# A change to a kernel

A Trainium2 kernel in Tile for eight cores. Each change is traced through the code before it is run; then its result is given, and at the end why.

## The inputs

From the reference program:

~~~python
kernel_name = 'mk_vit_tower_d1_tok_img512_r4_c966cf'
~~~

The reference program's inputs, by name, type and shape, before any split over the cores:

~~~text
x: bfloat16 [64, 3, 224, 224]
L0_tok_W: bfloat16 [128, 2352]
L0_tok_b: bfloat16 [128]
L0_tok_class_token: bfloat16 [1, 128]
L0_tok_pos_embed: bfloat16 [65, 128]
L0_attn_Wq: bfloat16 [128, 128]
L0_attn_bq: bfloat16 [128]
L0_attn_Wk: bfloat16 [128, 128]
L0_attn_bk: bfloat16 [128]
L0_attn_Wv: bfloat16 [128, 128]
L0_attn_bv: bfloat16 [128]
L0_attn_Wo: bfloat16 [128, 128]
L0_attn_bo: bfloat16 [128]
L0_ffn_ln_scale: bfloat16 [128]
L0_ffn_ln_bias: bfloat16 [128]
L0_ffn_shared_in_w: bfloat16 [512, 128]
L0_ffn_shared_out_w: bfloat16 [128, 256]
L0_ffn_shared_out_b: bfloat16 [128]
L0_ffn_expert_in_w: bfloat16 [512, 128]
L0_ffn_expert_out_weight: bfloat16 [8, 128, 256]
L0_ffn_expert_out_bias: bfloat16 [8, 128]
L0_ffn_group_gate_w: bfloat16 [2, 128]
L0_ffn_expert_gate_w: bfloat16 [8, 128]
L0_ffn_group_bias: bfloat16 [2]
L0_ffn_expert_bias: bfloat16 [8]
~~~

## The kernel

This version passes the check below. Lines that stand in the diff are not repeated here, as marked.

~~~python
from concourse import mybir
import concourse.bass as bass
BF = mybir.dt.bfloat16
F32 = mybir.dt.float32
ALU = mybir.AluOpType
ACT = mybir.ActivationFunctionType
AX = mybir.AxisListType
LN_EPS = 1e-5
NI = 4
NW = 2
SEQ = 65
L = NI * SEQ
NP = NI * 64
H = NI // 2
def input_shard_spec():
    return {"x": (("core_a", "core_b", "hbm"), None, None, None)}
def kernel(tc, ins, outs):
    nc = tc.nc
    x = ins["x"]
    out = outs[0]
    V, S, G, T = nc.vector, nc.scalar, nc.gpsimd, nc.tensor
    with tc.sbuf_pool(name="const", bufs=1) as cp, \
            tc.sbuf_pool(name="work", bufs=2) as wp, \
# ... lines 24 to 37 stand in the diff
                with tc.tile_critical(name=f"loadx{w}{hf}", done={(sem, 16 * 3 * H): [xt[w][hf]]}):
                    for j in range(H):
                        for c in range(3):
                            nc.sync.dma_start(
                                out=xt[w][hf][64 * hf + 14 * c:64 * hf + 14 * (c + 1), j, :].rearrange("p (a b) -> p a b", a=8),
                                in_=x[w * NI + hf * H + j, c].rearrange("(a p e) w -> p a (e w)", a=8, e=2)).then_inc(sem, 16)
        ones = cp.tile([128, 128], BF, name="ones")
        V.memset(ones[:], 1.0)
        wz = cp.tile([128, 512], BF, name="wz")
        V.memset(wz[:].bitcast(F32), 0.0)
        vec = cp.tile([32, 128], BF, name="vec")
        V.memset(vec[:], 0.0)
        V.memset(W[:, 2352:3584].bitcast(F32), 0.0)
        V.memset(W[:, 3584 + 2352:].bitcast(F32), 0.0)
        ident = cp.tile([128, 128], BF, name="ident")
        G.memset(ident[:], 0.0)
        G.affine_select(out=ident[:], in_=ident[:], compare_op=ALU.not_equal, fill=1.0, base=0,
                        pattern=[[-1, 128]], channel_multiplier=1)
        wu = ptok.tile([128, 512], F32, name="wu", tag="tok0")
        for k in range(9):
            T.matmul(wu[:], lhsT=ones[:], rhs=wz[:], start=True, stop=True)
        S.preload_act_table_set("natural_log_exp_and_others")
        onem = cp.tile([128, 128], BF, name="onem")
        V.memset(onem[:], 1.0 / 128)
        onem32 = cp.tile([128, 128], F32, name="onem32")
        V.memset(onem32[:], 1.0 / 128)
        cmat = cp.tile([128, 128], BF, name="cmat")
        V.tensor_sub(cmat[:], ident[:], onem[:])
        cmat32 = cp.tile([128, 128], F32, name="cmat32")
        V.tensor_copy(cmat32[:], cmat[:])
        b16 = cp.tile([128, 8, 16], BF, name="b16")
        G.affine_select(out=b16[:], in_=ones[:].rearrange("p (a b) -> p a b", a=8), compare_op=ALU.is_ge, fill=0.0,
                        base=0, pattern=[[-16, 8], [0, 16]], channel_multiplier=1)
        G.affine_select(out=b16[:], in_=b16[:], compare_op=ALU.is_ge, fill=0.0,
                        base=15, pattern=[[16, 8], [0, 16]], channel_multiplier=-1)
        parm = cp.tile([128, 2], F32, name="parm")
        for p in range(2):
            V.reduce_sum(parm[:, p:p + 1], b16[:, p::2, 0], axis=AX.X)
        id64 = cp.tile([128, 64], BF, name="id64")
        V.tensor_add(id64[:], ident[:, 0:64], ident[:, 64:128])
        halfo = cp.tile([128, 2, 65], BF, name="halfo")
        V.memset(halfo[:], 0.0)
        V.memset(halfo[0:64, 0, :], 1.0)
        V.memset(halfo[64:128, 1, :], 1.0)
        oexp = cp.tile([65, 2, 2, 16], BF, name="oexp")
        V.memset(oexp[:], 0.0)
        for p in range(2):
            V.memset(oexp[:, p, p, :], 1.0)
        thr = cp.tile([128, 4, 4], F32, name="thr")
        V.memset(thr[:], -1e-37)
        G.affine_select(out=thr[:], in_=thr[:], compare_op=ALU.is_gt,
                        fill=0.0, base=0, pattern=[[1, 4], [-1, 4]], channel_multiplier=0)
        epsc = cp.tile([128, 3], F32, name="epsc")
        V.memset(epsc[:, 0:1], LN_EPS)
        V.memset(epsc[:, 1:2], LN_EPS * LN_EPS / (1.0 + LN_EPS))
        V.memset(epsc[:, 2:3], 1e-6)
        ones32 = cp.tile([1, 128], F32, name="ones32")
        V.memset(ones32[:], 1.0)
        pe = cp.tile([65, 128], BF, name="pe")
        wqkvo = cp.tile([128, 4, 128], BF, name="wqkvo")
        grow = cp.tile([1, 10], BF, name="grow")
        vec2 = cp.tile([32, 128], BF, name="vec2")
        V.memset(vec2[:], 0.0)
        G.dma_start(out=pe[:], in_=ins["L0_tok_pos_embed"][:, :])
        G.dma_start(out=vec[0:1, :], in_=ins["L0_tok_b"][:].unsqueeze(0))
        G.dma_start(out=vec[1:2, :], in_=ins["L0_tok_class_token"][:, :])
        for r, n in enumerate(["L0_attn_bq", "L0_attn_bk", "L0_attn_bv", "L0_attn_bo"]):
            G.dma_start(out=vec[2 + r:3 + r, :], in_=ins[n][:].unsqueeze(0))
        for r, n in enumerate(["L0_attn_Wq", "L0_attn_Wk", "L0_attn_Wv", "L0_attn_Wo"]):
            G.dma_start(out=wqkvo[:, r, :], in_=ins[n][:, :])
        for r, n in enumerate(["L0_ffn_ln_scale", "L0_ffn_ln_bias"]):
            G.dma_start(out=vec2[r:r + 1, :], in_=ins[n][:].unsqueeze(0))
        G.dma_start(out=vec2[2:4, :], in_=ins["L0_ffn_group_gate_w"][:, :])
        G.dma_start(out=vec2[4:12, :], in_=ins["L0_ffn_expert_gate_w"][:, :])
        G.dma_start(out=grow[:, 0:2], in_=ins["L0_ffn_group_bias"][:].unsqueeze(0))
        G.dma_start(out=grow[:, 2:10], in_=ins["L0_ffn_expert_bias"][:].unsqueeze(0))
        vex = [cp.tile([65, 2, NI, 4, 2, 16], BF, name=f"vex{w}") for w in range(NW)]
        for w in range(NW):
            V.memset(vex[w][:].rearrange("s p i r a d -> s (p i r a d)").bitcast(F32), 0.0)
        win = cp.tile([128, 2, 4, 128], BF, name="win")
        nc.sync.dma_start(out=win[:, 1], in_=ins["L0_ffn_expert_in_w"].rearrange("(a p) c -> p a c", p=128))
        nc.sync.dma_start(out=win[:, 0], in_=ins["L0_ffn_shared_in_w"].rearrange("(a p) c -> p a c", p=128))
        wex = cp.tile([128, 8, 256], BF, name="wex")
        nc.sync.dma_start(out=wex[:], in_=ins["L0_ffn_expert_out_weight"].rearrange("e c k -> c e k"))
        wso = cp.tile([128, 256], BF, name="wso")
        nc.sync.dma_start(out=wso[:], in_=ins["L0_ffn_shared_out_w"][:, :])
        eb = cp.tile([9, 128], BF, name="eb")
        G.dma_start(out=eb[0:8, :], in_=ins["L0_ffn_expert_out_bias"][:, :])
        G.dma_start(out=eb[8:9, :], in_=ins["L0_ffn_shared_out_b"][:].unsqueeze(0))
        hT = [cp.tile([128, NI, SEQ], F32, name=f"hT{w}") for w in range(NW)]
        hb = [cp.tile([128, NI, SEQ], BF, name=f"hb{w}") for w in range(NW)]
        hcb = [cp.tile([128, NI, SEQ], F32, name=f"hcb{w}") for w in range(NW)]
        hc2 = [cp.tile([128, NP + (NI * NW if w == NW - 1 else 0)], F32, name=f"hc2{w}") for w in range(NW)]
        h2 = [cp.tile([128, NP + (NI * NW if w == NW - 1 else 0)], BF, name=f"h2{w}") for w in range(NW)]
        qcm = cp.tile([128, 8], BF, name="qcm")
        cnt = []
        for w in range(NW):
            c_ = cp.tile([128, 3, 9], BF, name=f"cnt{w}")
            V.memset(c_[:, :, 8:9], 1.0)
            cnt.append(c_)
        mine = cp.tile([128, 5, 128], BF, name="mine")
        V.memset(mine[:, 4, :], 0.0)
        every = cp.tile([128, 8, 5, 128], BF, name="every")
        with tc.manual_schedule(engines={mybir.EngineType.PE}):
            V.tensor_copy(W[:, 3584:3584 + 2352], W[:, 0:2352])
# ... lines 143 to 150 stand in the diff
                    S.copy(WT[:, g * 8:(g + 1) * 8, :], pt[:])
                else:
                    V.tensor_copy(WT[:, g * 8:(g + 1) * 8, :], pt[:])
            def tokens(w, chunk):
                tps = [ptok.tile([128, H, 64], F32, name=f"tok{hf}", tag=f"tok{hf}") for hf in range(2)]
                xv = [xt[w][hf][64 * hf:64 * hf + 42].rearrange("p i (a e x j) -> p i a e x j", a=8, e=2, x=8) for hf in range(2)]
                for s in range(56):
                    for hf in range(2):
                        T.matmul(tps[hf][:].rearrange("p i (a x) -> p i a x", a=8), lhsT=WT[64 * hf:64 * hf + 42, s, :],
                                 rhs=xv[hf][:, :, :, s // 28, :, s % 28], start=s == 0, stop=s == 55)
                    if (s + 1) % chunk == 0 and s != 55:
                        yield
                tokens_out(w, tps)
                yield
            def tokens_out(w, tps):
                for dst in (hb[w], hT[w]):
# ... lines 167 to 172 stand in the diff
            T.transpose(pv[:, 0:32], vec[:, :], ident[0:32, 0:32])
            colf = cp.tile([128, 32], F32, name="colf")
            V.tensor_copy(colf[:], pv[:, 0:32])
            pv2 = sml([128, 66], BF, "pv2")
            T.transpose(pv2[:, 0:65], pe[:, :], ident[0:65, 0:65])
            peT = cp.tile([128, 65], BF, name="peT")
            V.tensor_copy(peT[:], pv2[:, 0:65])
            ccol = cp.tile([128, 1], F32, name="ccol")
            V.tensor_mul(ccol[:], colf[:, 1:2], peT[:, 0:1])
            for w in range(NW):
                V.tensor_copy(hb[w][:, :, 0], ccol[:].broadcast_to([128, NI]))
                G.tensor_copy(hT[w][:, :, 0], ccol[:].broadcast_to([128, NI]))
            next(tokA)
            wT = cp.tile([128, 4, 128], BF, name="wT")
            pt = sml([128, 4, 128], BF, "ptq")
            for r in range(4):
                T.transpose(pt[:, r, :], wqkvo[:, r, :], ident[:])
            S.copy(wT[:], pt[:, 0:4, :])
            def prep():
                bvb = cp.tile([128, 2], BF, name="bvb")
                V.tensor_copy(bvb[:, 0:1], colf[:, 4:5])
                pb = sml([128, 16], F32, "pb")
                T.matmul(pb[:, 0:1], lhsT=wT[:, 3, :], rhs=bvb[:, 0:1], start=True, stop=True)
                V.tensor_add(bo2[:], pb[:, 0:1], colf[:, 5:6])
                wm = cp.tile([128, 1], F32, name="wm")
                V.reduce_sum(wm[:], wT[:, 3, :], axis=AX.X)
                V.tensor_scalar_mul(wm[:], wm[:], -1.0 / 128)
                wc = cp.tile([128, 128], F32, name="wc")
                V.tensor_scalar_add(wc[:], wT[:, 3, :], wm[:])
                V.tensor_copy(woc[:, 0, :], wc[:])
                V.tensor_sub(woc[:, 1, :], wc[:], woc[:, 0, :])
                yield
                cb = sml([128, 16], F32, "cb")
                T.matmul(cb[:, 0:1], lhsT=cmat32[:], rhs=bo2[:], start=True, stop=True)
                V.tensor_copy(cbo[:], cb[:, 0:1])
                yield
                pw = sml([128, 32], BF, "pw")
                T.transpose(pw[:], vec2[:, :], ident[0:32, 0:32])
                V.tensor_copy(col2[:], pw[:])
                V.tensor_scalar_mul(ls2[:], col2[:, 0:1], (1.0 + LN_EPS) ** -0.5)
                V.tensor_scalar_mul(gT32[:], col2[:, 2:12], ls2[:])
                pg = sml([1, 10], F32, "pg")
                T.matmul(pg[:], lhsT=col2[:, 1:2], rhs=col2[:, 2:12], start=True, stop=True)
                V.tensor_add(grow32[:], pg[:], grow[:])
                yield
            bo2 = cp.tile([128, 1], F32, name="bo2")
            woc = cp.tile([128, 2, 128], BF, name="woc")
            cbo = cp.tile([128, 1], F32, name="cbo")
            col2 = cp.tile([128, 32], F32, name="col2")
# ... lines 222 to 320 stand in the diff
                                 start=p == 0, stop=p == 1, tile_position=(0, 32 * r), skip_group_check=True)
                for i in range(NI):
                    for p in range(2):
# ... lines 324 to 344 stand in the diff
                                       in1=hT[w][:, :, 0], op0=ALU.add, op1=ALU.add)
            def ffn(w):
                last = w == NW - 1
# ... lines 348 to 354 stand in the diff
                S.activation(rs2[:], va2[:], ACT.Ln, bias=epsc[:, 1:2])
                e_ = S.activation(rs2[:], rs2[:], ACT.Exp, scale=-0.5)
                if last:
                    with tc.issue_after(e_.ins if hasattr(e_, "ins") else e_):
                        S.preload_act_table_set("exp_and_others")
                V.tensor_mul(rs2[:], hc2[w][:], rs2[:])
                fl = wp.tile([128, M], BF, name="fl")
                V.tensor_scalar(fl[:], rs2[:], ls2[:], col2[:, 1:2], op0=ALU.mult, op1=ALU.add)
                tt = [(slice(0, NP, 2), 128), (slice(1, NP, 2), 128)]
# ... lines 364 to 402 stand in the diff
                V.tensor_tensor(ind[:, :, 1], lgs[:, :, 1], lgs[:, :, 0], ALU.is_gt)
                m1 = wp.tile([128, nt, 2], F32, name="m1")
                V.tensor_reduce(m1[:], ev, axis=AX.X, op=ALU.max)
                ex = wp.tile([128, nt, 2, 4], F32, name="ex")
                V.tensor_sub(ex[:], ev, m1[:].unsqueeze(3).broadcast_to([128, nt, 2, 4]))
                S.activation(ex[:], ex[:], ACT.Exp)
                rank = wp.tile([128, nt * 2, 4], F32, name="rank")
                gm = wp.tile([128, nt * 2, 4, 4], F32, name="gm")
                ec = wp.tile([128, nt * 2, 4], F32, name="ec")
                G.tensor_copy(ec[:].rearrange("p (t g) e -> p t g e", g=2), ev)
                ej = ec[:].unsqueeze(2).broadcast_to([128, nt * 2, 4, 4])
                ei = ec[:].unsqueeze(3).broadcast_to([128, nt * 2, 4, 4])
                G.tensor_sub(gm[:], ej, ei)
                V.tensor_tensor(gm[:], gm[:], thr[:].unsqueeze(1).broadcast_to([128, nt * 2, 4, 4]), ALU.is_gt)
                V.tensor_reduce(rank[:], gm[:], axis=AX.X, op=ALU.add)
                cw = cnt[w]
                indb = ind[:].unsqueeze(3).broadcast_to([128, nt, 2, 4])
                rk4 = rank[:].rearrange("p (t g) e -> p t g e", g=2)
# ... lines 421 to 427 stand in the diff
                d = wp.tile([128, nt], F32, name="d")
                V.scalar_tensor_tensor(out=d[:], in0=zd[:, 0], scalar=1e-8, in1=zd[:, 1], op0=ALU.mult, op1=ALU.add)
# ... lines 430 to 463 stand in the diff
                        T.matmul(f[0:m], lhsT=gg[0][:, kc, sl], rhs=soT[:, kc, :], start=False, stop=False)
                    for e in range(8):
                        T.matmul(f[0:m], lhsT=ident[0:m, 0:m], rhs=prs[t][0:m, e, :], start=False, stop=e == 7)
                    dst = mine[0:m, 4, :] if t == 2 else mine[:, 2 * w + t, :]
                    if t % 2:
                        V.tensor_copy(dst, f[0:m])
                    else:
                        S.copy(dst, f[0:m])
                    yield
            winT = cp.tile([128, 8, 128], BF, name="winT")
# ... lines 474 to 481 stand in the diff
                    V.tensor_scalar_mul(winT[:, 4 * u + 2:4 * u + 4], pt[:, 2:4], 0.5)
# ... lines 483 to 516 stand in the diff
            cc.wait_inc(recv, 16, acquire=[every[:]])
        ov = out.rearrange("(r b) s c -> r b s c", r=8)
        for w in range(NW):
            for i in range(NI):
                b = w * NI + i
                (nc.sync if b % 2 else S).dma_start(
                    out=ov[:, b, 1:65, :].rearrange("r (p e) c -> p r (e c)", e=2),
                    in_=every[32 * i:32 * i + 32, :, 2 * w:2 * w + 2, :].rearrange("p r a c -> p r (a c)"))
        nc.sync.dma_start(out=ov[:, :, 0, :].rearrange("r b c -> b r c"), in_=every[0:8, :, 4, :])
~~~

## The check

Each version is built for the chip and then run in the instruction-level simulator with its race detector on. The run must end, and the outputs must be finite and agree with the reference within bounds. A version can fail by a data race, a semaphore race, a deadlock, NaN or inf, wrong values, a read of memory that it has not written, or a refusal by the build. The simulator fills memory that was never written with NaN and refuses most reads of bytes that still belong to an earlier tile. Tile gives a tile its slot at its first write; tiles of one tag take their slots in the order in which the code first writes them, while other ready work may be reordered; a deadlock over slots is found when the kernel is built.

## Change 1, to the kernel above

~~~diff
--- before.py
+++ after.py
@@ -24,14 +24,14 @@
             tc.psum_pool(name="ptok", bufs=1) as ptok, \
             tc.psum_pool(name="pwa", bufs=3) as pwa, \
             tc.psum_pool(name="pwb", bufs=3) as pwb:
-        cur = [0]
-        def sml(shape, dt, name):
-            return (pwa, pwb)[cur[0]].tile(shape, dt, name=name, tag="m")
+        def sml(shape, dt, name, w=0):
+            return (pwa, pwb)[w].tile(shape, dt, name=name, tag="m")
+        def tk(shape, dt, name, k):
+            return ptok.tile(shape, dt, name=name, tag=f"tok{k}")
         W = cp.tile([128, 128 * 56], BF, name="W")
-        lsem = [tc.alloc_semaphore(f"load{k}") for k in range(5)]
-        with tc.tile_critical(name="loadw", done={(lsem[4], 16): [W]}):
-            nc.sync.dma_start(out=W[:, :2352], in_=ins["L0_tok_W"][:, :]).then_inc(lsem[4], 16)
+        nc.sync.dma_start(out=W[:, :2352], in_=ins["L0_tok_W"][:, :])
         xt = [[cp.tile([128, H, 3584], BF, name=f"xt{w}{hf}") for hf in range(2)] for w in range(NW)]
+        lsem = [tc.alloc_semaphore(f"load{k}") for k in range(4)]
         for w in range(NW):
             for hf in range(2):
                 sem = lsem[2 * w + hf]
@@ -143,8 +143,7 @@
             WT = cp.tile([128, 56, 128], BF, name="WT")
             Wv = W[:].rearrange("p (m s) -> p m s", s=56)
             for g in range(7):
-                cur[0] = g % 2
-                pt = sml([128, 8, 128], BF, "pt")
+                pt = sml([128, 8, 128], BF, "pt", g % 2)
                 for u in range(8):
                     T.transpose(pt[:, u, :], Wv[:, :, g * 8 + u], ident[:])
                 if g % 2:
@@ -167,6 +166,7 @@
                     for hf in range(2):
                         V.scalar_tensor_tensor(out=dst[:, hf * H:(hf + 1) * H, 1:65], in0=tps[hf][:], scalar=colf[:, 0:1],
                                                in1=peT[:, 1:65].unsqueeze(1).broadcast_to([128, H, 64]), op0=ALU.add, op1=ALU.mult)
+            npair = NI // 2
             tokA = tokens(0, 28)
             next(tokA)
             pv = sml([128, 96], BF, "pv")
@@ -222,99 +222,106 @@
             ls2 = cp.tile([128, 1], F32, name="ls2")
             gT32 = cp.tile([128, 10], F32, name="gT32")
             grow32 = cp.tile([1, 10], F32, name="grow32")
+            def flat(t):
+                return t[:].rearrange("p i s -> p (i s)")
             def attention(w):
-                last = w == NW - 1
-                hbf = hb[w][:].rearrange("p i s -> p (i s)")
-                hc = sml([128, L], F32, "hc")
+                hbf = flat(hb[w])
+                hc = sml([128, L], F32, "hc", w)
                 T.matmul(hc[:], lhsT=cmat[:], rhs=hbf, start=True, stop=True)
                 yield
                 sq = wp.tile([128, L], BF, name="sq")
                 S.square(sq[:], hc[:])
-                va = sml([128, L], F32, "va")
+                va = sml([128, L], F32, "va", w)
                 T.matmul(va[:], lhsT=onem[:], rhs=sq[:], start=True, stop=True)
                 yield
                 rstd = wp.tile([128, L], F32, name="rstd")
                 S.activation(rstd[:], va[:], ACT.Ln, bias=epsc[:, 0:1])
                 S.activation(rstd[:], rstd[:], ACT.Exp, scale=-0.5)
                 xn = wp.tile([128, NI, SEQ], BF, name="xn")
-                xnf = xn[:].rearrange("p i s -> p (i s)")
+                xnf = flat(xn)
                 V.tensor_mul(xnf, hc[:], rstd[:])
-                kp = sml([128, L], F32, "kp")
+                kp = sml([128, L], F32, "kp", w)
                 T.matmul(kp[:], lhsT=wT[:, 1, :], rhs=xnf, start=True, stop=True)
+                qp = sml([128, L], F32, "qp", w)
+                T.matmul(qp[:], lhsT=wT[:, 0, :], rhs=xnf, start=True, stop=True)
+                yield
                 kr = wp.tile([128, NI, SEQ], BF, name="kr")
-                krf = kr[:].rearrange("p i s -> p (i s)")
+                krf = flat(kr)
                 V.tensor_scalar(krf, kp[:], colf[:, 3:4], 0.0, op0=ALU.add, op1=ALU.max)
-                qp = sml([128, L], F32, "qp")
-                T.matmul(qp[:], lhsT=wT[:, 0, :], rhs=xnf, start=True, stop=True)
-                qr = wp.tile([128, L], BF, name="qr")
-                S.activation(qr[:], qp[:], ACT.Relu, bias=colf[:, 2:3])
-                yield
-                ks = sml([128, L], F32, "ks")
-                T.matmul(ks[:], lhsT=b16[:].rearrange("p a b -> p (a b)"), rhs=krf, start=True, stop=True)
-                vp = sml([65, NI, 4, 2, 16], F32, "vp")
+                qr = wp.tile([128, NI, SEQ], BF, name="qr")
+                S.activation(flat(qr), qp[:], ACT.Relu, bias=colf[:, 2:3])
+                vp = sml([65, NI, 4, 2, 16], F32, "vp", w)
                 for i in range(NI):
                     T.matmul(vp[:, i].rearrange("p r a d -> p (r a d)"), lhsT=xn[:, i, :], rhs=wT[:, 2, :], start=True, stop=True)
-                yield
-                hcp = sml([128, L], F32, "hcp")
-                T.matmul(hcp[:], lhsT=cmat32[:], rhs=hT[w][:].rearrange("p i s -> p (i s)"), start=True, stop=True)
-                V.tensor_scalar_add(hcb[w][:].rearrange("p i s -> p (i s)"), hcp[:], cbo[:])
-                rk = wp.tile([128, L], F32, name="rk")
-                S.activation(rk[:], ks[:], ACT.Ln, bias=epsc[:, 2:3])
-                S.activation(rk[:], rk[:], ACT.Exp, scale=-1.0)
+                ks = sml([128, L], F32, "ks", w)
+                T.matmul(ks[:], lhsT=b16[:].rearrange("p a b -> p (a b)"), rhs=krf, start=True, stop=True)
+                kq = tk([128, npair, 4, 2], F32, "kq", 0)
+                for i in range(NI):
+                    pr, hf = divmod(i, 2)
+                    T.matmul(kq[64 * hf:64 * hf + 64, pr].rearrange("q r a -> q (r a)"), lhsT=kr[:, i, 1:65], rhs=b16[:, :, 0],
+                             start=True, stop=True)
                 kx = wp.tile([128, 2, NI, SEQ], BF, name="kx")
                 for p in range(2):
                     V.tensor_scalar_mul(kx[:, p].rearrange("p i s -> p (i s)"), krf, parm[:, p:p + 1])
-                q = wp.tile([128, NI, SEQ], BF, name="q")
-                qf = q[:].rearrange("p i s -> p (i s)")
-                V.tensor_mul(qf, qr[:], rk[:])
+                rk = wp.tile([128, NI, SEQ], F32, name="rk")
+                S.activation(flat(rk), ks[:], ACT.Ln, bias=epsc[:, 2:3])
+                S.activation(flat(rk), flat(rk), ACT.Exp, scale=-1.0)
+                rkq = wp.tile([128, npair, 4, 2], F32, name="rkq")
+                V.tensor_scalar_add(rkq[:], kq[:], 1e-6)
+                V.reciprocal(rkq[:], rkq[:])
+                for p in range(2):
+                    S.copy(vex[w][:, p, :, :, p, :], vp[:, :, :, p, :])
+                yield
+                ngs = []
+                for r in range(4):
+                    s1 = tk([128, npair, 2, SEQ], F32, "s1", (r + 1) % 2)
+                    for i in range(NI):
+                        pr, hf = divmod(i, 2)
+                        T.matmul(s1[64 * hf:64 * hf + 64, pr], lhsT=qr[32 * r:32 * r + 32, i, 1:65],
+                                 rhs=kx[32 * r:32 * r + 32, :, i, :], start=True, stop=True)
+                    ngr = wp.tile([128, npair, 2], F32, name=f"ngr{r}")
+                    V.tensor_reduce(ngr[:], s1[:], axis=AX.X, op=ALU.max, negate=True)
+                    ngm = wp.tile([128, npair, 2], BF, name=f"ngm{r}")
+                    V.tensor_mul(ngm[:], ngr[:], rkq[:, :, r, :])
+                    ngs.append(ngm)
+                    if r == 1:
+                        yield
+                yield
                 qx = wp.tile([128, NI, 2, 64], BF, name="qx")
                 for p in range(2):
-                    V.tensor_scalar_mul(qx[:, :, p, :], q[:, :, 1:65], parm[:, p:p + 1])
-                for p in range(2):
-                    V.tensor_copy(vex[w][:, p, :, :, p, :], vp[:, :, :, p, :])
+                    V.scalar_tensor_tensor(out=qx[:, :, p, :], in0=qr[:, :, 1:65], scalar=parm[:, p:p + 1], in1=rk[:, :, 1:65],
+                                           op0=ALU.mult, op1=ALU.mult)
                 if w == 0:
-                    V.tensor_mul(qcm[:], b16[:, :, 0], q[:, 0, 0:1].broadcast_to([128, 8]))
-                npair = NI // 2
-                ngs = []
-                for r in range(4):
-                    s1 = sml([128, npair, 2, SEQ], F32, "s1")
-                    for i in range(NI):
-                        pr, hf = divmod(i, 2)
-                        T.matmul(s1[64 * hf:64 * hf + 64, pr], lhsT=q[32 * r:32 * r + 32, i, 1:65],
-                                 rhs=kx[32 * r:32 * r + 32, :, i, :], start=True, stop=True)
-                    ngm = wp.tile([128, npair, 2], BF, name=f"ngm{r}")
-                    V.tensor_reduce(ngm[:], s1[:], axis=AX.X, op=ALU.max, negate=True)
-                    ngs.append(ngm)
-                yield
-                c1 = sml([8, NI, SEQ], F32, "c1")
+                    qc = wp.tile([128, 1], F32, name="qc")
+                    V.tensor_mul(qc[:], qr[:, 0, 0:1], rk[:, 0, 0:1])
+                    V.tensor_mul(qcm[:], b16[:, :, 0], qc[:].broadcast_to([128, 8]))
+                P = wp.tile([65, 4, 2, NI, SEQ], BF, name="P")
+                c1 = sml([8, NI, SEQ], F32, "c1", w)
                 T.matmul(c1[:].rearrange("h i s -> h (i s)"), lhsT=qcm[:], rhs=krf, start=True, stop=True)
                 ngc = wp.tile([8, NI], BF, name="ngc")
                 V.tensor_reduce(ngc[:], c1[:], axis=AX.X, op=ALU.max, negate=True)
-                P = wp.tile([65, 4, 2, NI, SEQ], BF, name="P")
-                sts = []
                 for r in range(4):
-                    st = sml([65, NI, 2, 64], F32, "st")
-                    sts.append(st)
+                    st = sml([65, NI, 2, 64], F32, "st", w)
                     for i in range(NI):
                         T.matmul(st[:, i], lhsT=kr[32 * r:32 * r + 32, i, :], rhs=qx[32 * r:32 * r + 32, i],
                                  start=i == 0, stop=False, skip_group_check=True)
-                yield
-                for r in range(4):
                     for i in range(NI):
                         pr, a = divmod(i, 2)
-                        T.matmul(sts[r][:, 2 * pr:2 * pr + 2, a, :], lhsT=ngs[r][:, pr, a:a + 1].broadcast_to([128, SEQ]),
+                        T.matmul(st[:, 2 * pr:2 * pr + 2, a, :], lhsT=ngs[r][:, pr, a:a + 1].broadcast_to([128, SEQ]),
                                  rhs=ident[:].rearrange("p (h q) -> p h q", h=2), start=False, stop=i == NI - 1,
                                  skip_group_check=True)
-                    S.activation(P[:, r, :, :, 1:65], sts[r][:].rearrange("s i a q -> s a i q"), ACT.Exp)
-                    yield
-                sc = sml([65, NI, 8], F32, "sc")
+                    S.activation(P[:, r, :, :, 1:65], st[:].rearrange("s i a q -> s a i q"), ACT.Exp)
+                    if r == 1:
+                        yield
+                sc = tk([65, NI, 8], F32, "sc", 0)
                 for i in range(NI):
                     T.matmul(sc[:, i, :], lhsT=kr[:, i, :], rhs=qcm[:], start=True, stop=False, skip_group_check=True)
-                    T.matmul(sc[:, i, :], lhsT=ngc[:, i:i + 1].broadcast_to([8, SEQ]), rhs=ident[0:8, 0:8], start=False, stop=True, skip_group_check=True)
+                    T.matmul(sc[:, i, :], lhsT=ngc[:, i:i + 1].broadcast_to([8, SEQ]), rhs=ident[0:8, 0:8], start=False, stop=True,
+                             skip_group_check=True)
                 S.activation(P[:, :, :, :, 0].rearrange("s r a i -> s (r a) i"), sc[:].rearrange("s i h -> s h i"), ACT.Exp)
                 yield
-                den = sml([128, NI, SEQ], F32, "den")
-                av = sml([128, NI, SEQ], F32, "av")
+                den = sml([128, NI, SEQ], F32, "den", w)
+                av = sml([128, NI, SEQ], F32, "av", w)
                 for p in range(2):
                     for r in range(4):
                         T.matmul(den[32 * r:32 * r + 32], lhsT=oexp[:, p].rearrange("s a d -> s (a d)"), rhs=P[:, r, p],
@@ -324,21 +331,27 @@
                         for r in range(4):
                             T.matmul(av[32 * r:32 * r + 32, i, :], lhsT=vex[w][:, p, i, r].rearrange("s a d -> s (a d)"), rhs=P[:, r, p, i, :],
                                      start=p == 0, stop=p == 1, tile_position=(0, 32 * r), skip_group_check=True)
+                hcp = sml([128, L], F32, "hcp", w)
+                T.matmul(hcp[:], lhsT=cmat32[:], rhs=flat(hT[w]), start=True, stop=True)
+                S.activation(flat(hcb[w]), hcp[:], ACT.Identity, bias=cbo[:])
                 yield
                 rd = wp.tile([128, L], F32, name="rd")
-                S.activation(rd[:], den[:].rearrange("p i s -> p (i s)"), ACT.Ln)
+                S.activation(rd[:], flat(den), ACT.Ln)
                 S.activation(rd[:], rd[:], ACT.Exp, scale=-1.0)
                 at = wp.tile([128, NI, SEQ], BF, name="at")
-                atf = at[:].rearrange("p i s -> p (i s)")
-                V.tensor_mul(atf, av[:].rearrange("p i s -> p (i s)"), rd[:])
-                opc = sml([128, NI, SEQ], F32, "opc")
+                V.tensor_mul(flat(at), flat(av), rd[:])
+                opc = sml([128, NI, SEQ], F32, "opc", w)
                 for k in range(2):
-                    T.matmul(opc[:].rearrange("p i s -> p (i s)"), lhsT=woc[:, k, :], rhs=atf, start=k == 0, stop=k == 1)
-                op = sml([128, NI, SEQ], F32, "op")
-                T.matmul(op[:].rearrange("p i s -> p (i s)"), lhsT=wT[:, 3, :], rhs=atf, start=True, stop=True)
-                yield
+                    T.matmul(flat(opc), lhsT=woc[:, k, :], rhs=flat(at), start=k == 0, stop=k == 1)
+                op = sml([128, NI, SEQ], F32, "op", w)
+                T.matmul(flat(op), lhsT=wT[:, 3, :], rhs=flat(at), start=True, stop=True)
+                yield
+                last = w == NW - 1
+                if last:
+                    V.tensor_add(hc2[w][:, NP + w * NI:NP + (w + 1) * NI], opc[:, :, 0], hcb[w][:, :, 0])
                 V.tensor_add(hc2[w][:, 0:NP].rearrange("p (i s) -> p i s", i=NI), opc[:, :, 1:65], hcb[w][:, :, 1:65])
-                V.tensor_add(hc2[NW - 1][:, NP + w * NI:NP + (w + 1) * NI], opc[:, :, 0], hcb[w][:, :, 0])
+                if not last:
+                    V.tensor_add(hc2[NW - 1][:, NP + w * NI:NP + (w + 1) * NI], opc[:, :, 0], hcb[w][:, :, 0])
                 V.scalar_tensor_tensor(out=h2[w][:, 0:NP].rearrange("p (i s) -> p i s", i=NI), in0=op[:, :, 1:65], scalar=bo2[:],
                                        in1=hT[w][:, :, 1:65], op0=ALU.add, op1=ALU.add)
                 V.scalar_tensor_tensor(out=h2[NW - 1][:, NP + w * NI:NP + (w + 1) * NI], in0=op[:, :, 0], scalar=bo2[:],
@@ -348,7 +361,7 @@
                 M = NP + (NI * NW if last else 0)
                 sq2 = wp.tile([128, M], F32, name="sq2")
                 S.square(sq2[:], hc2[w][:])
-                va2 = sml([128, M], F32, "va2")
+                va2 = sml([128, M], F32, "va2", w)
                 T.matmul(va2[:], lhsT=onem32[:], rhs=sq2[:], start=True, stop=True)
                 yield
                 rs2 = wp.tile([128, M], F32, name="rs2")
@@ -364,39 +377,35 @@
                 if last:
                     tt.append((slice(NP, M), NI * NW))
                 nt = len(tt)
-                lg = sml([128, 3, 10], F32, "lg")
+                lg = tk([128, 3, 10], F32, "lg", 0)
                 if last:
                     V.memset(lg[:, 2, :], 0.0)
-                gg = [None, None]
-                def swiglu(u):
-                    g_ = wp.tile([128, 2, M], BF, name=f"g{u}")
-                    for j in range(2):
-                        yield
-                        a = sml([128, M], F32, "a")
-                        T.matmul(a[:], lhsT=winT[:, 4 * u + j, :], rhs=fl[:], start=True, stop=True)
-                        b = sml([128, M], F32, "b")
-                        T.matmul(b[:], lhsT=winT[:, 4 * u + 2 + j, :], rhs=fl[:], start=True, stop=True)
-                        th = wp.tile([128, M], F32, name="th")
-                        sg = wp.tile([128, M], BF, name="sg")
-                        ab = wp.tile([128, M], BF, name="ab")
-                        if last:
-                            S.activation(sg[:], a[:], ACT.Tanh, scale=0.5)
-                            V.scalar_tensor_tensor(out=ab[:], in0=sg[:], scalar=1.0, in1=a[:], op0=ALU.add, op1=ALU.mult)
-                        else:
-                            S.activation(th[:], a[:], ACT.Exp, scale=-1.0)
-                            V.tensor_scalar(th[:], th[:], 1.0, 1e18, op0=ALU.add, op1=ALU.min)
-                            S.activation(th[:], th[:], ACT.Ln, scale=0.5)
-                            S.activation(sg[:], th[:], ACT.Exp, scale=-1.0)
-                            V.tensor_mul(ab[:], sg[:], a[:])
-                        V.tensor_mul(g_[:, j], ab[:], b[:])
-                    gg[u] = g_
+                gg = [wp.tile([128, 2, M], BF, name=f"g{u}") for u in range(2)]
+                def swiglu(u, j):
+                    a = sml([128, M], F32, "a", w)
+                    T.matmul(a[:], lhsT=winT[:, 4 * u + j, :], rhs=fl[:], start=True, stop=True)
+                    b = sml([128, M], F32, "b", w)
+                    T.matmul(b[:], lhsT=winT[:, 4 * u + 2 + j, :], rhs=fl[:], start=True, stop=True)
+                    th = wp.tile([128, M], F32, name="th")
+                    sg = wp.tile([128, M], BF, name="sg")
+                    ab = wp.tile([128, M], BF, name="ab")
+                    if last:
+                        S.activation(sg[:], a[:], ACT.Tanh, scale=0.5)
+                        V.scalar_tensor_tensor(out=ab[:], in0=sg[:], scalar=1.0, in1=a[:], op0=ALU.add, op1=ALU.mult)
+                    else:
+                        S.activation(th[:], a[:], ACT.Exp, scale=-1.0)
+                        V.tensor_scalar(th[:], th[:], 1.0, 1e18, op0=ALU.add, op1=ALU.min)
+                        S.activation(th[:], th[:], ACT.Ln, scale=0.5)
+                        S.activation(sg[:], th[:], ACT.Exp, scale=-1.0)
+                        V.tensor_mul(ab[:], sg[:], a[:])
+                    V.tensor_mul(gg[u][:, j], ab[:], b[:])
                 for t, (sl, m) in enumerate(tt):
                     T.matmul(lg[0:m, t, :], lhsT=rs2[:, sl], rhs=gT32[:], start=True, stop=False, skip_group_check=True)
                     T.matmul(lg[0:m, t, :], lhsT=ones32[0:1, 0:m], rhs=grow32[:], start=False, stop=True, skip_group_check=True)
-                yield from swiglu(1)
-                yield
                 lgs = wp.tile([128, nt, 10], F32, name="lgs")
                 V.tensor_copy(lgs[:], lg[:, 0:nt, :])
+                swiglu(1, 0)
+                yield
                 ev = lgs[:, :, 2:10].rearrange("p t (g e) -> p t g e", g=2)
                 ind = wp.tile([128, nt, 2], F32, name="ind")
                 V.tensor_tensor(ind[:, :, 0], lgs[:, :, 0], lgs[:, :, 1], ALU.is_ge)
@@ -421,7 +430,7 @@
                 cwv = cw[:, 0:nt, 0:8].rearrange("p t (g e) -> p t g e", g=2)
                 V.scalar_tensor_tensor(out=cwv, in0=rk4, scalar=2.0, in1=indb, op0=ALU.is_lt, op1=ALU.mult)
                 wz2 = wp.tile([128, 2, nt, 2, 4], F32, name="wz2")
-                V.tensor_mul(wz2[:, 0], ex[:], indb)
+                G.tensor_mul(wz2[:, 0], ex[:], indb)
                 V.tensor_mul(wz2[:, 1], ex[:], cwv)
                 zd = wp.tile([128, 2, nt], F32, name="zd")
                 V.tensor_reduce(zd[:].rearrange("p k t -> p (k t)"), wz2[:].rearrange("p k t g e -> p (k t) (g e)"), axis=AX.X, op=ALU.add)
@@ -430,34 +439,37 @@
                 V.reciprocal(d[:], d[:])
                 comb = wp.tile([128, nt, 8], F32, name="comb")
                 V.tensor_mul(comb[:], wz2[:, 1].rearrange("p t g e -> p t (g e)"), d[:].unsqueeze(2).broadcast_to([128, nt, 8]))
+                swiglu(1, 1)
                 yield
                 cT = wp.tile([9, 3, 128], BF, name="cT")
-                pc = sml([9, 3, 128], BF, "pc")
+                pc = tk([9, 3, 128], BF, "pc", 1)
                 for t, (sl, m) in enumerate(tt):
                     T.transpose(pc[:, t, 0:m], cw[0:m, t, :], ident[0:m, 0:m])
                 V.tensor_copy(cT[:, 0:2, :], pc[:, 0:2, :])
                 if last:
                     V.tensor_copy(cT[:, 2, 0:NI * NW], pc[:, 2, 0:NI * NW])
+                swiglu(0, 0)
+                yield
                 prs = []
                 for t, (sl, m) in enumerate(tt):
-                    ys = []
+                    pr_ = wp.tile([128, 8, 128], BF, name=f"pr{t}")
                     for e4 in range(2):
-                        y = sml([128, 4, 128], F32, "y")
-                        ys.append(y)
+                        y = tk([128, 4, 128], F32, "y", e4)
                         for kc in range(2):
                             T.matmul(y[0:m], lhsT=gg[1][:, kc, sl], rhs=exT[:, kc, 4 * e4:4 * e4 + 4, :],
                                      start=kc == 0, stop=kc == 1)
-                    pr_ = wp.tile([128, 8, 128], BF, name=f"pr{t}")
-                    V.tensor_mul(pr_[0:m, 0:4], ys[0][0:m], comb[0:m, t, 0:4].unsqueeze(2).broadcast_to([m, 4, 128]))
-                    V.tensor_mul(pr_[0:m, 4], ys[1][0:m, 0], comb[0:m, t, 4:5].broadcast_to([m, 128]))
-                    for e in range(5, 8):
-                        S.mul(pr_[0:m, e, :], ys[1][0:m, e - 4, :], comb[0:m, t, e:e + 1])
+                        if e4 == 0:
+                            V.tensor_mul(pr_[0:m, 0:4], y[0:m], comb[0:m, t, 0:4].unsqueeze(2).broadcast_to([m, 4, 128]))
+                        else:
+                            V.tensor_mul(pr_[0:m, 4], y[0:m, 0], comb[0:m, t, 4:5].broadcast_to([m, 128]))
+                            for e in range(5, 8):
+                                S.mul(pr_[0:m, e, :], y[0:m, e - 4, :], comb[0:m, t, e:e + 1])
                     prs.append(pr_)
+                    if t == 0:
+                        swiglu(0, 1)
                     yield
-                    if t == 0:
-                        yield from swiglu(0)
                 for t, (sl, m) in enumerate(tt):
-                    f = ptok.tile([128, 128], F32, name="f", tag=f"tok{t % 2}")
+                    f = sml([128, 128], F32, "f", w)
                     T.matmul(f[0:m], lhsT=h2[w][:, sl], rhs=ident[:], start=True, stop=False)
                     T.matmul(f[0:m], lhsT=cT[:, t, 0:m], rhs=eb[:], start=False, stop=False)
                     for kc in range(2):
@@ -474,8 +486,8 @@
             soT = cp.tile([128, 2, 128], BF, name="soT")
             exT = cp.tile([128, 2, 8, 128], BF, name="exT")
             def ffn_weights():
-                for u in range(2):
-                    pt = sml([128, 4, 128], BF, "pt")
+                for u in (1, 0):
+                    pt = tk([128, 4, 128], BF, "pt", u)
                     for r in range(4):
                         T.transpose(pt[:, r, :], win[:, u, r, :], ident[:])
                     S.copy(winT[:, 4 * u:4 * u + 2], pt[:, 0:2])
@@ -483,34 +495,33 @@
                     yield
                 for kc in range(2):
                     for e4 in range(2):
-                        pt = sml([128, 4, 128], BF, "pt")
+                        pt = tk([128, 4, 128], BF, "pt", e4)
                         for e in range(4):
                             T.transpose(pt[:, e, :], wex[:, 4 * e4 + e, kc * 128:(kc + 1) * 128], ident[:])
                         (V.tensor_copy if e4 else S.copy)(exT[:, kc, 4 * e4:4 * e4 + 4], pt[:])
                         yield
-                pt = sml([128, 2, 128], BF, "pt")
+                pt = tk([128, 2, 128], BF, "pt", 0)
                 for r in range(2):
                     T.transpose(pt[:, r, :], wso[:, r * 128:(r + 1) * 128], ident[:])
                 S.copy(soT[:], pt[:])
                 yield
-            cur[0] = 0
-            for _ in prep():
-                pass
-        for w in range(NW):
-            cur[0] = w
-            for _ in attention(w):
-                pass
-            if w == 0:
-                cur[0] = 1
-                for _ in tokens(1, 56):
-                    pass
-        cur[0] = 0
-        for _ in ffn_weights():
-            pass
-        for w in range(NW):
-            cur[0] = w
-            for _ in ffn(w):
-                pass
+            def chain(*gs):
+                for g_ in gs:
+                    yield from g_
+            wa = chain(attention(0), ffn(0))
+            wb = chain(attention(1), ffn(1))
+            fb = chain(tokens(1, 14))
+            for _ in range(4):
+                next(wa)
+                next(fb, None)
+            fill = chain(prep(), ffn_weights())
+            DONE = object()
+            for _ in range(40):
+                ea = next(wa, DONE)
+                eb_ = next(wb, DONE)
+                ec_ = next(fill, DONE)
+                if ea is DONE and eb_ is DONE and ec_ is DONE:
+                    break
         with tc.collective(replica_groups=[list(range(8))], shared_outs=[every[:]], sems=1) as cc:
             (recv,) = cc.sems
             cc.remote_dma_broadcast_einops(every[:], mine[:], remote_sem=recv, repeat="R p a f -> S p R a f")
~~~

### Trace

1. The hunks in order.
- Pool helpers: `sml` takes `w` (pwa or pwb, tag "m", 3 slots each). The new `tk` gives tiles in `ptok`, tag `tok{k}`, with `bufs=1`.
- W load: the critical section and `lsem[4]` go; a plain `nc.sync.dma_start` into `W[:, :2352]` stays.
- WT loop: `g % 2` is passed in place of `cur[0]`.
- `npair` moves out of `attention`.
- Attention: new yields; `kq` (tok0), `rkq`, `s1` (tok1/tok0), `sc` (tok0); `qx` built from `qr` and `rk`; `hcp` moved late and read by ScalarE.
- ffn: `lg` (tok0), `pc` (tok1), `y` (tok0/tok1), `f` moved to pwa/pwb; `swiglu` becomes a plain function; one multiply goes to GpSimd.
- ffn_weights: `pt` moves to tok tags, u order 1 then 0.
- Driver: interleaved generators, now at twelve spaces of indentation.

2. W load. `V.tensor_copy(W[:, 3584:3584 + 2352], W[:, 0:2352])` and the transposes read W. The tile and its DMA are now both ordinary tracked accesses, so the framework generates the wait on the full completion. The removed block carried the increment on `lsem[4]` and its declared completion, and nothing printed waits on that semaphore elsewhere. The loop over xt uses `lsem[2 * w + hf]`, indices 0 to 3, which matches `range(4)`. The memsets cover columns 2352:3584 and 5936 upward, disjoint from the DMA. Closed.

3. Does the new multiply `G.tensor_mul(wz2[:, 0], ex[:], indb)` touch PSUM? `wz2`, `ex` and `ind` all come from `wp`, the SBUF work pool. The Trainium skill's PSUM page bars GpSimd from PSUM only, so the operand is legal.

4. Is the `kq` matmul well formed? Its lhsT is `kr[:, i, 1:65]`, 128 by 64; its rhs is `b16[:, :, 0]`, 128 by 8; its output is 64 partitions from 64*hf, 8 fp32 columns. i = 0,1 fill pr 0 in halves 0 and 1, and i = 2,3 fill pr 1. All 128 by 2 by 4 by 2 elements are written before `rkq` reads them. Shapes agree.

5. The algebra of `ngm`. The old score used q = qr*rk before the maximum. The new one takes the negated maximum over unscaled scores, then multiplies by `rkq[:, :, r, :]`, the reciprocal of the head sum plus 1e-6. `kr` is a ReLU output, so the factor is positive and commutes with the maximum. The head index is 2r+a, and the b16 column order splits as (r a), so the factor is the matching one.

6. Under what order does PE run the interleaved driver? `with tc.manual_schedule(engines={mybir.EngineType.PE}):` stands at eight spaces, and `def tokens`, `def attention` and `def ffn_weights` are inside it at twelve. The removed loops `for w in range(NW):` stood at eight spaces, outside the block, where the scheduler could order PE. The new `wa = chain(attention(0), ffn(0))` and both loops stand at twelve, inside it. So the matmuls they issue belong to the manually scheduled engine, PE, and keep the order in which the generators emit them.

7. What do the four trips of `next(wa)` then `next(fb, None)` emit? `tokens(1, 14)` allocates `tps` with tags tok0 and tok1, and yields when `(s + 1) % chunk == 0 and s != 55`: after s = 13, 27 and 41. Its fourth segment holds s = 42..55 and `tokens_out`. Attention's first segments end at the yields after `hc`, after `va`, after `qp`, and after the `vex` copies.
- Trip 1: `hc`; then s = 0..13, whose first matmuls write tps[0] and tps[1], taking the only tok0 and tok1 slots.
- Trip 2: `va`; s = 14..27.
- Trip 3: `kp`, `qp`; s = 28..41.
- Trip 4: `vp`, `ks`, `kq`; then s = 42..55 and `tokens_out`.

8. Were the slots free for tokens(1) at trip 1? tokens(0) ended at `next(tokA)`: its first call ran s = 0..27, the second ran 28..55 and `tokens_out`, whose reads are on VectorE. `wu` on tok0 came earlier. No PE instruction behind trip 1 is needed, so the slots pass on properly.

9. Can `kq` get its slot at trip 4? `kq = tk([128, npair, 4, 2], F32, "kq", 0)` carries tag tok0 in a pool with `bufs=1`. The holder is tokens(1)'s tps[0], first written at trip 1. Its release needs all its accessors: matmuls up to s = 55 with `stop=s == 55`, and the `V.scalar_tensor_tensor` reads in `tokens_out`. At the `kq` matmul only s = 0..41 have been emitted. The s = 42..55 matmuls sit behind `kq` on PE, because `next(fb, None)` follows `next(wa)` in the same trip.

10. Following that: the first `kq` matmul waits for tok0 to be released; the release waits for VectorE's read of tps[0]; that read waits for the s = 55 matmul; that matmul stands after `kq` in PE's fixed order. The cycle is closed. A free scheduler could put s = 42..55 ahead of `kq`, but PE's order is manual here. There is no second tok0 slot, and `tk` has no other pool.

11. Do the pwa slots relieve or add to this? `hc`, `va`, `kp` fill three; `qp` takes a freed slot once `xn` is computed; `vp` and `ks` take the next ones as they drain through ScalarE and VectorE. None of these needs a later PE instruction, so they neither break nor cause the cycle.

12. Later producers, briefly. With wa four segments ahead, prep writes `woc`, `bo2` at main trip 1 and `cbo` at trip 2; `hcp` comes at trip 5 and `opc` at trip 6. `winT` is written at trips 4 and 5, before `swiglu(1, 0)` at trip 8. `exT` ends at trip 9 and `y` starts at trip 11. These orders hold.

13. Weighing: the slot cycle on tok0 between `kq` and the unfinished tokens(1) accumulation is fixed by the emission order and does not depend on timing. It would be met while slots are assigned, before any numeric comparison. The other changed places closed as far as printed. The forecast is a deadlock over slots, found at build.

Verdict before the run: it deadlocks (chance of passing: 6 in 100).

### Result

The version deadlocked.

~~~text
concourse.bass_interp.DeadlockException: Deadlock detected!
Tile kq_597 (needed by I-598, InstMatmult from kernel.py::261) is waiting for a slot of tag 'tok0' of pool 'ptok' (bufs=1); all of that tag's slots are held by tok0_487.
If the tiles on a line above must be live at the same time, raise bufs= for their tag or give some of them another tag.
Core 0, ins I-599, InstMatmult from kernel.py::261 deadlocked waiting for instruction I-598, InstMatmult from kernel.py::261 to start in instruction I-599
Core 0, ins I-600, InstMatmult from kernel.py::261 deadlocked waiting for instruction I-598, InstMatmult from kernel.py::261 to start in instruction I-600
Core 0, ins I-609, InstTensorScalarPtr from kernel.py::270 deadlocked waiting for instruction I-600, InstMatmult from kernel.py::261 to complete in instruction I-609
Core 0, ins I-609, InstTensorScalarPtr from kernel.py::270 deadlocked waiting for instruction I-599, InstMatmult from kernel.py::261 to complete in instruction I-609
Core 0, ins I-610, InstReciprocal from kernel.py::271 deadlocked waiting for instruction I-609, InstTensorScala
~~~

## Trying a fix

Steps 9 and 10 found it: `kq_597`, whose first write is I-598, waits for the single slot of `tok0`, held by `tok0_487`, the unfinished `tps[0]` of `tokens(1, 14)`. Each trip must emit the token segment before the attention segment.

~~~diff
--- before.py
+++ after.py
@@ -513,6 +513,6 @@
             fb = chain(tokens(1, 14))
             for _ in range(4):
+                next(fb, None)
                 next(wa)
-                next(fb, None)
             fill = chain(prep(), ffn_weights())
             DONE = object()
~~~

Trip 4 now emits s = 42..55 and `tokens_out` before `kq`, so its slot wait points only backwards on PE. Later `tk` tiles are written and read inside one segment, and pwa and pwb tiles also drain without later matmuls, so three slots each suffice. PSUM stays at eight banks. The remaining risk is a fault hidden by the deadlock, in left-out lines or in the values of the rearranged softmax. Chance of passing: 88 in 100.

The patched version passed the check.

The pass confirms that emitting s = 42..55 and `tokens_out` before `kq` cures the deadlock; it was not run on a chip. The first try's "Each trip must emit the token segment before the attention segment" is too strong: only the fourth trip must, since `kq` is emitted there. Its "drain without later matmuls" is also too broad: the last read of `hc`, `V.tensor_mul(xnf, hc[:], rstd[:])`, needs the later matmul into `va`, but that one is emitted before any tile that takes the slot of `hc`, so no cycle arises. All of the change stays. The patch gives up having `hc`, `va` and `kp`, `qp` ahead of the token segments of their trips. No further place shows the slip.

## Why change 1 failed

The rule that decides holds where a tag has one slot and the engine that makes the next first write of the tag runs in a fixed order: every instruction of that engine that the release of the slot needs must be emitted before that write. The slot count comes from `bufs=1` and the message, the order from `tc.manual_schedule(engines={mybir.EngineType.PE})`.

Before the change, `attention` took its PSUM tiles from pwa and pwb and none from `ptok`, and `tokens(1, 56)` ran as one piece after `attention(0)`, so no attention tile could wait for a token slot.

On a chip. The build stops while the instructions are being ordered, so no program exists and nothing reaches a chip.

The trace in hindsight. Steps 9 and 10 decided the case and hold: the `tok0` slot was still in use when `kq` needed it, with the work that would free it behind `kq` on PE.

Recounts hold: four segments of 14 steps in `tokens(1, 14)`, and in the main loop `hcp` at trip 5, `opc` at trip 6, `swiglu(1, 0)` at trip 8 and `y` at trip 11.

Step 6 took PE's order under `tc.manual_schedule` to be the emission order without a printed rule. The deadlock and the patched version, which changes only the order of emission, bear it out. The failing version stopped before the semaphore removal in step 2 and the algebra in step 5 could be tested; the patched version keeps both and passed, though no run tested either alone.

To carry over. When generators are interleaved under a manually ordered engine and share a tag with one slot, list per trip which segment first writes the tag and which segments emit the uses of the tile holding it. Every instruction of the ordered engine that those uses are or depend on must be emitted before that engine's next first write of the tag.
